# A change to a kernel

A Trainium2 kernel in Tile. Each change is traced through the code before it is run; then its result is given, and at the end why.

## The inputs

From the reference program:

~~~python
kernel_name = 'mk_perceiver_d1_seqx_r8_b6b185'
~~~

The reference program's inputs, by name, type and shape:

~~~text
x: float32 [16, 32, 512]
ctx_4096: float32 [16, 512, 512]
L0_xattn_W_lin1: float32 [64, 256]
L0_xattn_b_lin1: float32 [64]
L0_xattn_W_lin2: float32 [64, 256]
L0_xattn_b_lin2: float32 [64]
L0_xattn_W_conv1: float32 [32, 64]
L0_xattn_W_conv2: float32 [64, 64]
L0_xattn_W_conv3: float32 [32, 128]
L0_attn_norm_w: float32 [512]
L0_attn_in_proj_w: float32 [18560, 512]
L0_attn_conv_w: float32 [10240, 4]
L0_attn_conv_b: float32 [10240]
L0_attn_dt_bias: float32 [128]
L0_attn_A_log: float32 [128]
L0_attn_Dp: float32 [128]
L0_attn_gnorm_w: float32 [8192]
L0_attn_out_proj_w: float32 [512, 8192]
L0_ffn_w1q: float32 [1376, 128]
L0_ffn_a1: float32 [2, 512]
L0_ffn_b1: float32 [1376, 2]
L0_ffn_w3q: float32 [1376, 128]
L0_ffn_a3: float32 [2, 512]
L0_ffn_b3: float32 [1376, 2]
L0_ffn_w2q: float32 [512, 344]
L0_ffn_a2: float32 [2, 1376]
L0_ffn_b2: float32 [512, 2]
~~~

## The kernel

This version passes the check below. Parts that the changes do not touch are left out, as marked.

~~~python
from contextlib import ExitStack
import concourse.bass as bass
import concourse.tile as tile
from concourse import mybir
from concourse.masks import make_identity
from concourse._compat import with_exitstack
F32 = mybir.dt.float32
F16 = mybir.dt.float16
BF16 = mybir.dt.bfloat16
I32 = mybir.dt.int32
AF = mybir.ActivationFunctionType
ALU = mybir.AluOpType
AX = mybir.AxisListType
PSUM = bass.MemoryType.PSUM
DRAM = bass.MemoryType.DRAM
P = 128
B = 16
C = 32
D = 512
NBG = 4
M = 4
K = 10
NG = 12
NGRP = -(-D // NG)
NB = 3
QB = NB * K
NJ = NG // NB
NI = NJ * 4
CB = 3
NCH = -(-NGRP // CB)
CW = CB * NG * K
CN = CB * NG
BITS = 10
EPS = 1e-5
KR = 10
BIG = float(1 << 24)
SM = 1.0 / float(32.0 ** 0.5)
H_M, G_M, SEQ = 128, 8, 32
D_INNER = 8192
NT = D_INNER // P
TG = NT // G_M
HT = 86
NHT = 16
@with_exitstack
def kernel_body(ctx: ExitStack, tc: tile.TileContext, I, out):
    nc = tc.nc
    const = ctx.enter_context(tc.tile_pool(name="const", bufs=1))
    dram = ctx.enter_context(tc.tile_pool(name="dram", bufs=1, space=DRAM))
    id32 = const.tile([P, P], F32, name="id32")
    make_identity(nc, id32)
    ones = const.tile([P, P], F32, name="ones")
    nc.vector.memset(ones, 1.0)
    xt = const.tile([P, NBG, D], F32, name="xt")
    nc.sync.dma_start(out=xt, in_=I["x"].rearrange("(g p) n -> p g n", p=P))
    def rstd_steps(pool, dst, var, k, key):
        t = pool.tile([P, k], F32, tag="rs_t", name=f"rst_{key}")
        nc.vector.tensor_scalar(t, var, EPS, None, ALU.add)
        s = pool.tile([P, k], F32, tag="rs_s", name=f"rss_{key}")
        nc.scalar.activation(s, t, AF.Ln)
        r = pool.tile([P, k], F32, tag="rs_r", name=f"rsr_{key}")
        nc.scalar.activation(r, s, AF.Exp, scale=-0.5)
        yield
        h = pool.tile([P, k], F32, tag="rs_h", name=f"rsh_{key}")
        nc.vector.tensor_tensor(h, r, r, ALU.mult)
        nc.vector.tensor_tensor(h, h, t, ALU.mult)
        nc.vector.tensor_scalar(h, h, -0.5, 1.5, ALU.mult, ALU.add)
        nc.vector.tensor_tensor(dst, r, h, ALU.mult)
    def rstd(*args):
        for _ in rstd_steps(*args):
            pass
    def layernorm_steps(pool, dst, src, key):
        st = pool.tile([P, 6], F32, tag="ln_st", name=f"lnst_{key}")
        nc.vector.bn_stats(st, src)
        mv = pool.tile([P, 2], F32, tag="ln_mv", name=f"lnmv_{key}")
        nc.vector.bn_aggr(mv, st)
        r = pool.tile([P, 1], F32, tag="ln_r", name=f"lnr_{key}")
        yield from rstd_steps(pool, r, mv[:, 1:2], 1, key)
        nc.vector.tensor_scalar(dst, src, mv[:, 0:1], r, ALU.subtract, ALU.mult)
    def layernorm(*args):
        for _ in layernorm_steps(*args):
            pass
    nc.scalar.preload_act_table_set("natural_log_exp_and_others")
    with ExitStack() as cx:
        graph_part(nc, tc, cx, I, dram, id32, ones, xt, layernorm_steps, rstd_steps)
    with ExitStack() as cx:
        scan_part(nc, tc, cx, I, id32, ones, xt, layernorm, rstd)
    with ExitStack() as cx:
        ffn_part(nc, tc, cx, I, id32, xt, layernorm, out)
def node_orders(nc, tc, I, dram, id32):
    own = dram.tile([M * B, KR, D], BF16, name="own")
    others = dram.tile([M * B, KR, D], BF16, name="others")
    with ExitStack() as cx:
        pool = cx.enter_context(tc.tile_pool(name="keys", bufs=1))
        tmp = cx.enter_context(tc.tile_pool(name="keys_tmp", bufs=3))
        ps = cx.enter_context(tc.tile_pool(name="keys_ps", bufs=2, space=PSUM))
        for dst, v, rows in ((own, -1.0, (0, 4)), (others, 1.0, (2, 7))):
            t = pool.tile([M * B, 3, D], BF16, name=f"sign{rows[0]}")
            nc.gpsimd.memset(t, v)
            for r0, n in zip(rows, (2, 3)):
                nc.sync.dma_start(out=dst[:, r0:r0 + n], in_=t[:, :n])
        NX = 3 * B
        X = pool.tile([NX, D], F32, name="X")
        nc.sync.dma_start(out=X, in_=I["coords"])
        mn = pool.tile([NX, 1], F32, name="mn")
        nc.vector.tensor_reduce(mn, X, AX.X, ALU.min)
        mx = pool.tile([NX, 1], F32, name="mx")
        nc.vector.tensor_reduce(mx, X, AX.X, ALU.max)
        rng = pool.tile([NX, 1], F32, name="rng")
        nc.vector.tensor_tensor(rng, mx, mn, ALU.subtract)
        nc.vector.tensor_scalar(rng, rng, 1e-6, None, ALU.add)
        rc = pool.tile([NX, 1], F32, name="rc")
        nc.vector.reciprocal(rc, rng)
        q0 = pool.tile([NX, 1], F32, name="q0")
        nc.vector.tensor_scalar(q0, rc, float(2 ** BITS - 1), None, ALU.mult)
        nrng = pool.tile([NX, 1], F32, name="nrng")
        nc.vector.tensor_scalar(nrng, rng, -1.0, None, ALU.mult)
        top = pool.tile([NX, 1], F32, name="top")
        nc.vector.memset(top, float(2 ** BITS - 1))
        rem = pool.tile([NX, 1], F32, name="rem")
        nc.scalar.activation(rem, q0, AF.Identity, bias=top, scale=nrng)
        scale = pool.tile([NX, 1], F32, name="scale")
        nc.scalar.activation(scale, rem, AF.Identity, bias=q0, scale=rc)
        v = pool.tile([NX, D], F32, name="v")
        nc.vector.tensor_scalar(v, X, mn, scale, ALU.subtract, ALU.mult)
        vi = pool.tile([NX, D], I32, name="vi")
        nc.vector.tensor_copy(vi, v)
        vf = pool.tile([NX, D], F32, name="vf")
        nc.vector.tensor_copy(vf, vi)
        over = pool.tile([NX, D], F32, name="over")
        nc.vector.tensor_tensor(over, vf, v, ALU.is_gt)
        nc.vector.tensor_tensor(vf, vf, over, ALU.subtract)
        nc.vector.tensor_scalar(vf, vf, 0.0, float(2 ** BITS - 1), ALU.max, ALU.min)
        pt = ps.tile([P, 4, NX], F32, tag="pt", name="pt")
        for c in range(4):
            nc.tensor.transpose(pt[:, c, :], vf[:, c * P:(c + 1) * P], id32[:NX, :NX])
        Q = pool.tile([P, 3, 4, B], I32, name="Q")
        nc.vector.tensor_copy(Q.rearrange("p a c b -> p c a b"), pt.rearrange("p c (a b) -> p c a b", a=3))
        N = 4 * B
        XX = pool.tile([P, 3, M, N], I32, name="XX")
        H = [pool.tile([P, 2, N], I32, name=f"H{i}") for i in range(3)]
# ... lines 141 to 147 left out
        def new(key):
            made.append(tmp.tile([P, 2 * N], I32, tag=key, name=f"{key}_{len(made)}"))
            return made[-1]
        def every_bit(src, k):
            m = new("m")
            nc.vector.tensor_scalar(m, src, 31 - k, 31, ALU.logical_shift_left, ALU.arith_shift_right)
            return m
        for k in range(BITS - 1, 0, -1):
            low = (1 << k) - 1
# ... lines 157 to 172 left out
        t = pool.tile([P, 2 * N], I32, name="gray")
# ... lines 174 to 179 left out
        W = M * N
        xx = XX.rearrange("p i m n -> p (i m n)")
        for s, mask in ((16, 0x030000FF), (8, 0x0300F00F), (4, 0x030C30C3), (2, 0x09249249)):
            sp = tmp.tile([P, 3 * W], I32, tag="sp", name=f"sp{s}", bufs=2)
# ... lines 184 to 186 left out
        key = pool.tile([P, W], I32, name="key")
        nc.vector.scalar_tensor_tensor(key, parts[1], 1, parts[2], ALU.logical_shift_left, ALU.bitwise_or)
        nc.vector.scalar_tensor_tensor(key, parts[0], 2, key, ALU.logical_shift_left, ALU.bitwise_or)
        hi = pool.tile([P, W], I32, name="hi")
        nc.vector.tensor_scalar(hi, key, 15, None, ALU.logical_shift_right)
        idx = pool.tile([P, M, 4, B], I32, name="idx")
        nc.gpsimd.iota(idx, pattern=[[0, M], [P, 4], [0, B]], base=0, channel_multiplier=1)
        lo = pool.tile([P, W], I32, name="lo")
        nc.vector.tensor_scalar(lo, key, (1 << 15) - 1, 9, ALU.bitwise_and, ALU.logical_shift_left)
        nc.vector.tensor_tensor(lo, lo, idx.rearrange("p m c b -> p (m c b)"), ALU.bitwise_or)
        keys = []
        for nm, src, scale in (("KH", hi, float(1 << 26)), ("KL", lo, 1.0)):
            t = pool.tile([P, 4, M, B], F32, name=nm)
# ... lines 200 to 204 left out
        for nm, src, n, r0 in (("rh", keys[0], 2, 0), ("rl", keys[1], 3, 4)):
            pr = ps.tile([M * B, D], F32, tag="pr", name=f"p{nm}")
# ... lines 207 to 210 left out
            r = pool.tile([M * B, D], F32, name=nm)
            nc.scalar.copy(r, pr)
            for k in range(n):
                t = pool.tile([M * B, D], BF16, name=f"{nm}{k}")
# ... lines 215 to 220 left out
def graph_part(nc, tc, cx, I, dram, id32, ones, xt, layernorm_steps, rstd_steps):
    gc = cx.enter_context(tc.tile_pool(name="gconst", bufs=1))
    own, others = node_orders(nc, tc, I, dram, id32)
    idb = gc.tile([P, P], BF16, name="idb")
    make_identity(nc, idb)
    id30 = gc.tile([P, QB], F32, name="id30")
# ... lines 227 to 229 left out
    smc = gc.tile([P, 1], F32, name="smc")
    nc.vector.tensor_reduce(smc, id30, AX.X, ALU.add)
    nc.vector.tensor_scalar(smc, smc, SM, None, ALU.mult)
    it2 = gc.tile([P, D], F16, name="it2")
    nc.gpsimd.iota(it2, pattern=[[2, D]], base=-(D - 1), channel_multiplier=0, allow_small_or_imprecise_dtypes=True)
    NQ = NG * K
    mL = gc.tile([P, 4, 32], BF16, name="mL")
    mR = gc.tile([P, NI * QB], BF16, name="mR")
# ... lines 238 to 253 left out
    with tc.tile_pool(name="wprep", bufs=1) as wp, tc.tile_pool(name="wprep_ps", bufs=1, space=PSUM) as wps:
        for L, co in ((1, 32), (2, 64)):
            wa = wp.tile([64, P], F32, name=f"wa{L}")
            nc.sync.dma_start(out=wa, in_=I[f"wlA{L}"])
            wc = wp.tile([64, P], F32, name=f"wc{L}")
            nc.sync.dma_start(out=wc, in_=I[f"wlC{L}"])
            wt = wp.tile([64, co], F32, name=f"wt{L}")
            nc.sync.dma_start(out=wt, in_=I[f"wcT{L}"])
            bl = wp.tile([64, 1], F32, name=f"bl{L}")
            nc.sync.dma_start(out=bl, in_=I[f"bl{L}"])
            npair = co // 32
            pw = wps.tile([P, 4, co], F32, tag="pw", name=f"pw{L}")
            for b in range(4):
# ... lines 267 to 270 left out
            wf = wp.tile([P, 4, co], F32, name=f"wf{L}")
            nc.vector.tensor_copy(wf, pw)
            WA = []
            for k in range(3):
                wk3 = gc.tile([P, 4, 4, co], BF16, name=f"WA{L}_{k}")
                nc.vector.memset(wk3, 0.0)
                for b in range(4):
                    rb = slice(32 * b, 32 * b + 32)
                    nc.vector.tensor_copy(wk3[rb, :, b], wf[rb])
                    if k < 2:
                        nc.vector.tensor_tensor(wf[rb], wf[rb], wk3[rb, :, b], ALU.subtract)
                WA.append(wk3)
            pc = wps.tile([P, co], F32, tag="pc", name=f"pc{L}")
# ... lines 284 to 289 left out
            WC = gc.tile([P, npair, P], F32, name=f"WC{L}")
            nc.vector.memset(WC, 0.0)
            for b in range(4):
                pr, k = divmod(b * co, P)
                nc.vector.tensor_copy(WC[32 * b:32 * b + 32, pr, k:k + co], pc[32 * b:32 * b + 32, :])
            wt4 = wp.tile([64, P], F32, name=f"wtr{L}")
# ... lines 296 to 298 left out
            pb = wps.tile([P, 1], F32, tag="pb", name=f"pb{L}")
            nc.tensor.matmul(pb, lhsT=wt4, rhs=bl, start=True, stop=True)
            HB = gc.tile([P, 1], F32, name=f"HB{L}")
            nc.vector.tensor_copy(HB, pb)
            layers.append((L, co, npair, WA, WC, HB))
        W3 = gc.tile([P, 4, P], F32, name="W3")
        nc.vector.memset(W3, 0.0)
        for b in range(4):
            cols = slice(32 * b, 32 * b + 32)
            for j in range(2):
                nc.sync.dma_start(out=W3[cols, j, cols], in_=I["wc3T"][32 * j:32 * j + 32])
            nc.sync.dma_start(out=W3[64 * (b % 2):64 * (b % 2) + 64, 2 + b // 2, cols], in_=I["wc3T"][64:128])
    keep = cx.enter_context(tc.tile_pool(name="gkeep", bufs=1))
    big = cx.enter_context(tc.tile_pool(name="gbig", bufs=1))
    wk = cx.enter_context(tc.tile_pool(name="gwk", bufs=2))
    sm = cx.enter_context(tc.tile_pool(name="gsm", bufs=3))
    ps_s = cx.enter_context(tc.tile_pool(name="gps_s", bufs=2, space=PSUM))
    ps_2 = cx.enter_context(tc.tile_pool(name="gps_2", bufs=2, space=PSUM))
    ps_1 = cx.enter_context(tc.tile_pool(name="gps_1", bufs=1, space=PSUM))
    rank = keep.tile([P, 4, M, B], F32, name="rank")
    DD = [keep.tile([P, 4, CW + 8], F16, name=f"DD{k}") for k in range(3)]
    DX = [keep.tile([P, 4, 4, CW], F16, name=f"DX{k}") for k in range(3)]
    EN = [keep.tile([P, NI, 32], F32, name=f"EN{k}") for k in range(2)]
    for t in (*DD, *DX, *EN):
        nc.gpsimd.memset(t, 0.0)
    F0 = [keep.tile([P, D], F32, name=f"F0_{g}") for g in range(NBG)]
    F1 = [keep.tile([P, D], F32, name=f"F1_{g}") for g in range(NBG)]
    KS = []
    for k in range(2):
        kl = keep.tile([P, M, D], BF16, name=f"kl{k}")
        kr = keep.tile([P, D], BF16, name=f"kr{k}")
        nc.gpsimd.memset(kl, 0.0)
        nc.gpsimd.memset(kr, 1.0)
        KS.append((kl, kr))
    def load_keys(b):
        kl, kr = KS[b % 2]
        for m in range(M):
            nc.sync.dma_start(out=kr[32 * m:32 * m + KR], in_=others[m * B + b])
            nc.sync.dma_start(out=kl[32 * m:32 * m + KR, m], in_=own[m * B + b])
    def compare(b, c, m):
        kl, kr = KS[b % 2]
        t = ps_1.tile([P, D], F32, tag="misc", bufs=2, name=f"kd{b}_{m}_{c}")
        nc.tensor.matmul(t, lhsT=kl[:, m, c * P:(c + 1) * P], rhs=kr, start=True, stop=True)
        sg = wk.tile([P, D], BF16, tag="sgn", name=f"sgn{b}_{m}_{c}", bufs=1)
        nc.scalar.activation(sg, t, AF.Sign, accum_out=rank[:, c, m, b:b + 1])
    def prep(g, layer):
        L, co, npair, WA, WC, HB = layers[layer]
        key = f"{L}_{g}"
        src = (F0, F1)[layer][g]
        if layer == 0:
            load_keys(4 * g)
            yield from layernorm_steps(sm, src, xt[:, g], f"g{g}")
        dC = dram.tile([P, D], F32, name=f"dC{key}")
        nc.sync.dma_start(out=dC, in_=src)
        pf = ps_1.tile([P, 4, P], F32, tag="misc", bufs=2, name=f"pf{key}")
        for c in range(4):
            nc.tensor.transpose(pf[:, c], src[:, c * P:(c + 1) * P], id32)
        FT = wk.tile([P, 4, P], F32, tag="FT", name=f"FT{key}", bufs=1)
        nc.scalar.copy(FT, pf)
        yield
        F3 = [wk.tile([P, 4, P], BF16, tag=f"F3_{k}", name=f"F3_{k}{key}", bufs=1) for k in range(3)]
        for k in range(3):
            nc.vector.tensor_copy(F3[k], FT)
            if k < 2:
                nc.vector.tensor_tensor(FT, FT, F3[k], ALU.subtract)
                yield
        c16 = wk.tile([P, D], F16, tag="c16", name=f"c16{key}", bufs=1)
        nc.vector.tensor_copy(c16, src)
        yield
        c32 = wk.tile([P, D], F32, tag="c32", name=f"c32{key}", bufs=1)
        nc.vector.tensor_copy(c32, c16)
        yield
        hc = wk.tile([P, npair, D], F32, tag="hc", name=f"hc{key}")
        for pr in range(npair):
            ph = ps_1.tile([P, D], F32, tag="misc", bufs=2, name=f"ph{key}_{pr}")
            nc.tensor.matmul(ph, lhsT=WC[:, pr], rhs=c32, start=True, stop=True)
            nc.scalar.activation(hc[:, pr], ph, AF.Identity, bias=HB)
            yield
        crep = big.tile([P, 4, D], F32, tag="crep", name=f"crep{key}", bufs=2)
        later = []
        def copies():
            for b in range(4):
                for m in range(M):
                    r = 32 * b + 8 * m
                    nc.sync.dma_start(
                        out=crep[r:r + 8], in_=dC[32 * b:32 * b + 32].rearrange("(h c) n -> c h n", h=4)
                    )
        later.append([1, copies])
        def tick():
            for t in list(later):
                t[0] -= 1
                if t[0] <= 0:
                    later.remove(t)
                    t[1]()
        yield
        fs = big.tile([P, 4, D + 4], F32, tag="fs", name=f"fs{key}", bufs=2)
        pend = []
        def place():
            b, c, ohs, pp = pend.pop()
            for m, oh in ohs:
                for k in range(3):
                    nc.tensor.matmul(
                        pp[32 * m:32 * m + 32, :], lhsT=F3[k][:, c, 32 * b:32 * b + 32], rhs=oh,
                        start=(c == 0 and k == 0), stop=(c == 3 and k == 2),
                    )
            if c < 3:
                return
            so = wk.tile([P, D], F32, tag="so", name=f"so{key}_{b}", bufs=2)
            nc.scalar.copy(so, pp)
            dS = dram.tile([P, D], F32, name=f"dS{key}_{b}")
            def store():
                nc.sync.dma_start(out=dS, in_=so)
                later.append([3, spread])
            def spread():
                for m in range(M):
                    r = 32 * b + 8 * m
                    nc.sync.dma_start(
                        out=fs[r:r + 8, :, :D], in_=dS[32 * m:32 * m + 32].rearrange("(h c) n -> c h n", h=4)
                    )
            later.append([2, store])
        for b in range(4):
            if layer == 0:
                for n in range(4 * M):
                    compare(4 * g + b, *divmod(n, M))
                    if pend:
                        place()
                    if n == 8 and b < 3:
                        load_keys(4 * g + b + 1)
                    tick()
                    yield
            pp = None
            for c in range(4):
                ohs = []
                for m in range(M):
                    oh = wk.tile([P, D], BF16, tag="oh", name=f"oh{key}_{b}_{m}_{c}", bufs=8)
                    nc.vector.tensor_scalar(
                        oh, it2, rank[:, c, m, 4 * g + b:4 * g + b + 1], None, ALU.is_equal
                    )
                    ohs.append((m, oh))
                    if m == 1:
                        tick()
                        yield
                if pend:
                    place()
                if c == 0:
                    pp = ps_1.tile([P, D], F32, tag="misc", bufs=2, name=f"pp{key}_{b}")
                pend.append((b, c, ohs, pp))
                tick()
                yield
        place()
        while later:
            tick()
            yield
        nc.vector.tensor_copy(fs[:, :, D:], fs[:, :, D - 1:D].to_broadcast([P, 4, 4]))
        made[key] = (fs, crep, hc)
    def piece(at, ch, slot):
        fs, crep, _ = made[at]
        d = DD[slot][:, :, :CW].rearrange("p h (n j) -> p h n j", j=K)
        n0, n1 = ch * CN, min((ch + 1) * CN, D)
        half = K // 2
        if ch == 0:
            for n in range(half):
                k = n + half + 1
                cen = crep[:, :, n:n + 1]
                nc.gpsimd.tensor_tensor(
                    d[:, :, n, :k], fs[:, :, :k], cen.to_broadcast([P, 4, k]), ALU.subtract
                )
                if k < K:
                    nc.gpsimd.tensor_tensor(
                        d[:, :, n, k:], fs[:, :, k - 1:k].to_broadcast([P, 4, K - k]),
                        cen.to_broadcast([P, 4, K - k]), ALU.subtract,
                    )
        m0 = max(n0, half)
        a = fs[:, :, m0 - half:n1 - half]
        win = bass.AP(a.tensor, a.offset, [*a.ap, (1, K)])
        nc.gpsimd.tensor_tensor(
            d[:, :, m0 - n0:n1 - n0], win,
            crep[:, :, m0:n1].unsqueeze(3).to_broadcast([P, 4, n1 - m0, K]), ALU.subtract,
        )
        for b in range(4):
            rb = slice(32 * b, 32 * b + 32)
            nc.sync.dma_start(out=DX[slot][rb, :, b], in_=DD[slot][rb, :, :CW])
    tails = []
    live = {}
    state = {}
    def begin(at):
        g, layer = order[at]
        L, co, npair, WA, WC, HB = layers[layer]
        key = keys[at]
        per = 4 // npair
        nst = -(-NGRP // per)
        mxo = wk.tile([P, npair, D], F32, tag="mxo", name=f"mxo{key}")
        stats = wk.tile([P, npair, nst, 6], F32, tag="stats", name=f"stats{key}")
        state[at] = key, co, npair, WA, made[key][2], per, mxo, stats
    def at_piece(at, gi):
        ch, r = divmod(gi, CB)
        return (at * NCH + ch) % 3, r * NQ
    def scores(at, gi):
        slot, c1 = at_piece(at, gi)
        d, dx = DD[slot], DX[slot]
        s = ps_s.tile([P, 512], F32, tag="s", name=f"s{at}_{gi}")[:, :NI * QB]
        nc.tensor.matmul(
            s, lhsT=mL.rearrange("p i q -> p (i q)"), rhs=mR, start=True, stop=False, skip_group_check=True
        )
        for j in range(NJ):
            c0 = c1 + j * QB
            for h in range(4):
                rh = slice(32 * h, 32 * h + 32)
                nc.tensor.matmul(
                    s[rh, j * 4 * QB:(j + 1) * 4 * QB].rearrange("p (b q) -> p b q", b=4),
                    lhsT=d[:, h, c0:c0 + 32], rhs=dx[:, h, :, c0:c0 + QB],
                    start=False, stop=(j == NJ - 1), skip_group_check=True,
                )
        live["s", at, gi] = s
    def greatest(at, gi):
        c = sm.tile([P, NI], BF16, tag="c", name=f"c{at}_{gi}")
        nc.vector.tensor_reduce(
            c, live["s", at, gi].rearrange("p (i q) -> p i q", q=QB), AX.X, ALU.max, negate=True
        )
        live["c", at, gi] = c
    def expo(at, gi):
        s, c = live.pop(("s", at, gi)), live.pop(("c", at, gi))
        nc.tensor.matmul(
            s, lhsT=idb, rhs=c.unsqueeze(2).to_broadcast([P, NI, QB]), start=False, stop=True,
            skip_group_check=True,
        )
        e = sm.tile([P, NI, QB], F32, tag="e1", name=f"e1{at}_{gi}", bufs=3)
        nc.scalar.activation(e, s.rearrange("p (i q) -> p i q", q=QB), AF.Exp, scale=smc)
        live["e1", at, gi] = e
    def weights(at, gi):
        e = live.pop(("e1", at, gi))
        z = sm.tile([P, NI], F32, tag="z", name=f"z{at}_{gi}")
        nc.vector.tensor_reduce(z, e, AX.X, ALU.add)
        rz = sm.tile([P, NI], F32, tag="rz", name=f"rz{at}_{gi}")
        nc.vector.reciprocal(rz, z)
        en = EN[(at * NGRP + gi) % 2]
        nc.gpsimd.tensor_tensor(en[:, :, :QB], e, rz.unsqueeze(2).to_broadcast([P, NI, QB]), ALU.mult)
    def turn(at, gi):
        e = sm.tile([P, NI, 32], F32, tag="e2", name=f"e2{at}_{gi}", bufs=2)
        en = EN[(at * NGRP + gi) % 2]
        nc.vector.transpose(e.rearrange("p i q -> p (i q)"), en.rearrange("p i q -> p (i q)"))
        live["e2", at, gi] = e
    def mapped(at, gi):
        key, co, npair, WA = state[at][:4]
        slot, c1 = at_piece(at, gi)
        d = DD[slot]
        us = sm.tile([P, NJ, 4 * co], F32, tag="us", name=f"us{at}_{gi}", bufs=4)
        u = None
        nj = NJ // npair
        for j in range(NJ):
            c0 = c1 + j * QB
            jj = j % nj
            if jj == 0:
                u = ps_2.tile([P, nj, 4 * co], F32, tag="u", name=f"u{at}_{gi}_{j}")
            for k in range(3):
                for h in range(4):
                    rh = slice(32 * h, 32 * h + 32)
                    nc.tensor.matmul(
                        u[rh, jj], lhsT=d[:, h, c0:c0 + 32], rhs=WA[k][:, h].rearrange("p b o -> p (b o)"),
                        start=(jj == 0 and k == 0), stop=(k == 2), skip_group_check=True,
                    )
            if jj == nj - 1:
                nc.scalar.copy(us[:, j - jj:j + 1], u)
        live["us", at, gi] = us
    def outputs(at, gi):
        key, co, npair, WA, hc, per = state[at][:6]
        us, e = live.pop(("us", at, gi)), live.pop(("e2", at, gi))
        slot = gi % per
        if slot == 0:
            live["h", at] = ps_2.tile([P, npair, per * NQ], F32, tag="h", name=f"h{at}_{gi}")
        h = live["h", at]
        for j in range(NJ):
            for b in range(4):
                pr, r = divmod(b * co, P)
                q0 = slot * NQ + j * QB
                nc.tensor.matmul(
                    h[r:r + co, pr, q0:q0 + QB], lhsT=us[:, j, b * co:(b + 1) * co],
                    rhs=e[:, 4 * j + b, :QB], start=True, stop=True,
                )
        if slot == per - 1 or gi == NGRP - 1:
            live["full", at, gi] = h
    def reduce(at, gi):
        key, co, npair, WA, hc, per, mxo, stats = state[at]
        h = live.pop(("full", at, gi), None)
        if h is None:
            return
        f0 = (gi - gi % per) * NG
        nn = min((gi + 1) * NG, D) - f0
        hs = sm.tile([P, npair, per * NG, K], F32, tag="hs", name=f"hs{at}_{gi}", bufs=1)
        nc.vector.tensor_tensor(
            hs[:, :, :nn], h[:, :, :nn * K].rearrange("p r (n j) -> p r n j", j=K),
            hc[:, :, f0:f0 + nn].unsqueeze(3).to_broadcast([P, npair, nn, K]), ALU.add,
        )
        nc.vector.tensor_reduce(mxo[:, :, f0:f0 + nn], hs[:, :, :nn], AX.X, ALU.max)
        for pr in range(npair):
            nc.vector.bn_stats(stats[:, pr, gi // per], hs[:, pr, :nn].rearrange("p n j -> p (n j)"))
        if gi == NGRP - 1:
            tails.append(end(at))
    def end(at):
        g, layer = order[at]
        key, co, npair, WA, hc, per, mxo, stats = state.pop(at)
        res = []
        for pr in range(npair):
            mv = sm.tile([P, 2], F32, tag="mv", name=f"mv{key}_{pr}")
            nc.vector.bn_aggr(mv, stats[:, pr].rearrange("p k s -> p (k s)"))
            r = sm.tile([P, 1], F32, tag="hr", name=f"hr{key}_{pr}")
            yield from rstd_steps(sm, r, mv[:, 1:2], 1, f"h{key}_{pr}")
            dst = F1[g] if layer == 0 else wk.tile([P, D], F32, tag=f"F2_{pr}", name=f"F2_{key}_{pr}", bufs=1)
            yield from lrelu_norm(dst, mxo[:, pr], mv[:, 0:1], r, f"{key}_{pr}")
            res.append(dst)
        if layer == 1:
            yield from finish(g, res)
    def lrelu_norm(dst, src, mean, r, key):
        t = wk.tile([P, D], F32, tag="lr", name=f"lr{key}", bufs=1)
        nc.vector.tensor_scalar(t, src, mean, r, ALU.subtract, ALU.mult)
        yield
        nc.vector.scalar_tensor_tensor(dst, t, 0.2, t, ALU.mult, ALU.max)
        yield
    def finish(g, F2):
        p3 = ps_1.tile([P, D], F32, tag="misc", bufs=2, name=f"p3_{g}")
        for j, f in enumerate((F0[g], F1[g], *F2)):
            nc.tensor.matmul(p3, lhsT=W3[:, j], rhs=f, start=(j == 0), stop=(j == 3))
        h3 = wk.tile([P, D], F32, tag="h3", name=f"h3_{g}", bufs=1)
        nc.scalar.copy(h3, p3)
        yield
        n3 = wk.tile([P, D], F32, tag="n3", name=f"n3_{g}", bufs=1)
        yield from layernorm_steps(sm, n3, h3, f"f{g}")
        yield
        nc.vector.scalar_tensor_tensor(n3, n3, 0.2, n3, ALU.mult, ALU.max)
        nc.vector.tensor_tensor(xt[:, g], xt[:, g], n3, ALU.add)
    made = {}
    order = [(0, 0), (1, 0), (0, 1), (1, 1), (2, 0), (3, 0), (2, 1), (3, 1)]
    keys = [f"{layers[layer][0]}_{g}" for g, layer in order]
    for _ in prep(*order[0]):
        pass
    for ch in range(2):
        piece(keys[0], ch, ch)
    def goes_on(at, part):
        if tails:
            if next(tails[0], tails) is tails:
                tails.pop()
            return
        if at + 1 >= len(order) or part <= 0:
            return
        if at + 1 not in ahead:
            ahead[at + 1] = [prep(*order[at + 1]), 0, 113 if order[at + 1][1] == 0 else 47]
        a = ahead[at + 1]
        while a[1] < a[2] * part:
            next(a[0], None)
            a[1] += 1
    ahead = {}
    blocks = [(at, gi) for at in range(len(order)) for gi in range(NGRP)]
    with tc.manual_schedule():
        for it in range(len(blocks) + 4):
            def do(step, lag):
                if 0 <= it - lag < len(blocks):
                    step(*blocks[it - lag])
            at, gi = blocks[it] if it < len(blocks) else (len(order), 0)
            if gi == 0 and it < len(blocks):
                begin(at)
            part = (gi - 6) / (NGRP - 12)
            do(expo, 1)
            do(turn, 3)
            do(scores, 0)
            do(reduce, 4)
            goes_on(at, part)
            do(greatest, 0)
            do(mapped, 0)
            do(weights, 1)
            do(outputs, 3)
            goes_on(at, part + 0.5 / (NGRP - 12))
            if it < len(blocks) and gi % CB == 0:
                p = at * NCH + gi // CB + 2
                to, ch = divmod(p, NCH)
                if to < len(order):
                    if ch == 0:
                        for _ in ahead[to][0]:
                            pass
                    piece(keys[to], ch, p % 3)
        for t in tails:
            for _ in t:
                pass
def scan_part(nc, tc, cx, I, id32, ones, xt, layernorm, rstd):
    sc = cx.enter_context(tc.tile_pool(name="sconst", bufs=1))
    wk = cx.enter_context(tc.tile_pool(name="swk", bufs=2))
    sm = cx.enter_context(tc.tile_pool(name="ssm", bufs=3))
    wpool = cx.enter_context(tc.tile_pool(name="sw", bufs=4))
    ps_p = cx.enter_context(tc.tile_pool(name="sps_p", bufs=2, space=PSUM))
    ps_m = cx.enter_context(tc.tile_pool(name="sps_m", bufs=2, space=PSUM))
    ps_y = cx.enter_context(tc.tile_pool(name="sps_y", bufs=2, space=PSUM))
    ps_o = cx.enter_context(tc.tile_pool(name="sps_o", bufs=2, space=PSUM))
    def load(name, shape):
        t = sc.tile(shape, F32, name=f"t_{name}")
        nc.sync.dma_start(out=t, in_=I[name])
        return t
    nw = load("norm_w", [P, 4])
    cw = load("conv_w", [P, 80, 4])
# ... lines 696 to 698 left out
    def bcast(name):
        t = sc.tile([P, H_M], F32, name=f"t_{name}")
        nc.sync.dma_start(out=t, in_=I[name].partition_broadcast(P))
        return t
    dtb = bcast("dt_bias")
    al = bcast("A_log")
    le = sc.tile([P, P], F32, name="le")
    gt = sc.tile([P, P], F32, name="gt")
# ... lines 707 to 714 left out
    hT = sc.tile([P, 4, D], F32, name="hT")
    u = sc.tile([P, 4, D], F32, name="u")
    for q in range(4):
        layernorm(sm, u[:, q], xt[:, q], f"s{q}")
        nc.gpsimd.tensor_tensor(xt[:, q], xt[:, q], u[:, q], ALU.add)
        sq = wk.tile([P, D], F32, tag="usq", name=f"usq{q}")
        ms = sm.tile([P, 1], F32, tag="ms", name=f"ms{q}")
        nc.scalar.activation(sq, u[:, q], AF.Square, accum_out=ms)
        nc.vector.tensor_scalar(ms, ms, 1.0 / D, None, ALU.mult)
        r = sm.tile([P, 1], F32, tag="msr", name=f"msr{q}")
        rstd(sm, r, ms, 1, f"ms{q}")
        nc.vector.tensor_scalar(u[:, q], u[:, q], r, None, ALU.mult)
    for k in range(4):
        pt = ps_m.tile([P, 4, P], F32, tag="m", name=f"pt{k}")
        for q in range(4):
            nc.tensor.transpose(pt[:, q], u[:, q, k * P:(k + 1) * P], id32)
        nc.vector.tensor_scalar(hT[:, k], pt.rearrange("p q t -> p (q t)"), nw[:, k:k + 1], None, ALU.mult)
    def project(t, tag):
        w = wpool.tile([P, 4, P], F32, tag="win", name=f"win{tag}", bufs=6)
        nc.sync.dma_start(out=w, in_=I["in_proj"][t])
        pp = ps_p.tile([P, D], F32, tag="p", name=f"pp{tag}")
        for k in range(4):
            nc.tensor.matmul(pp, lhsT=w[:, k], rhs=hT[:, k], start=(k == 0), stop=(k == 3))
        return pp
    def convolve(dst, t, tag):
        pp = project(NT + t, f"c{tag}")
        y = wk.tile([P, B, SEQ], F32, tag="cy", name=f"cy{tag}", bufs=3)
        nc.scalar.activation(
            y.rearrange("p b s -> p (b s)"), pp, AF.Identity, bias=cb[:, t:t + 1], scale=cw[:, t, 3:4]
        )
        pv = pp.rearrange("p (b s) -> p b s", b=B)
        for sh in (1, 2, 3):
            nc.vector.scalar_tensor_tensor(
                y[:, :, sh:], pv[:, :, :SEQ - sh], cw[:, t, 3 - sh:4 - sh], y[:, :, sh:], ALU.mult, ALU.add
            )
        nc.scalar.activation(dst, y.rearrange("p b s -> p (b s)"), AF.Silu)
    wdt = wpool.tile([P, 4, P], F32, tag="win", name="wdt", bufs=6)
    nc.sync.dma_start(out=wdt, in_=I["in_proj"][2 * NT + 16])
    pd = ps_m.tile([P, 4, H_M], F32, tag="m", name="pd")
    for q in range(4):
# ... lines 755 to 758 left out
    dt = sc.tile([P, 4, H_M], F32, name="dt")
    dA = sc.tile([P, 4, H_M], F32, name="dA")
    with tc.tile_pool(name="soft", bufs=1) as sp:
        xd = sp.tile([P, 4, H_M], F32, name="xd")
        nc.vector.tensor_tensor(xd, pd, dtb.unsqueeze(1).to_broadcast([P, 4, H_M]), ALU.add)
        ab = sp.tile([P, 4, H_M], F32, name="ab")
        nc.scalar.activation(ab, xd, AF.Abs)
        e = sp.tile([P, 4, H_M], F32, name="e")
        nc.scalar.activation(e, ab, AF.Exp, scale=-1.0)
        s = sp.tile([P, 4, H_M], F32, name="s")
        nc.vector.tensor_scalar(s, e, 2.0, None, ALU.add)
        nc.vector.reciprocal(s, s)
        nc.vector.tensor_tensor(s, s, e, ALU.mult)
        s2 = sp.tile([P, 4, H_M], F32, name="s2")
        nc.vector.tensor_tensor(s2, s, s, ALU.mult)
        acc = sp.tile([P, 4, H_M], F32, name="acc")
        nc.vector.tensor_scalar(acc, s2, 2.0 / 17.0, None, ALU.mult)
        for n in range(15, 2, -2):
            nc.vector.scalar_tensor_tensor(acc, acc, 2.0 / n, s2, ALU.add, ALU.mult)
        nc.vector.scalar_tensor_tensor(acc, acc, 2.0, s, ALU.add, ALU.mult)
        nc.vector.scalar_tensor_tensor(dt, xd, 0.0, acc, ALU.max, ALU.add)
        ea = sp.tile([P, H_M], F32, name="ea")
        nc.scalar.activation(ea, al, AF.Exp)
# ... lines 782 to 784 left out
    CB = sc.tile([P, G_M, 4, P], F32, name="CB")
    with tc.tile_pool(name="bc", bufs=2) as bp:
        for g in range(G_M):
            Bg = bp.tile([P, D], F32, tag="Bg", name=f"Bg{g}")
            convolve(Bg, NT + g, f"B{g}")
            Cg = bp.tile([P, D], F32, tag="Cg", name=f"Cg{g}")
            convolve(Cg, NT + G_M + g, f"C{g}")
            pc = ps_m.tile([P, 4, P], F32, tag="m", name=f"pcb{g}")
            for q in range(4):
                tq = slice(q * P, (q + 1) * P)
                nc.tensor.matmul(pc[:, q], lhsT=Bg[:, tq], rhs=Cg[:, tq], start=True, stop=True)
            nc.vector.tensor_tensor(CB[:, g], pc, le.unsqueeze(1).to_broadcast([P, 4, P]), ALU.mult)
    big = cx.enter_context(tc.tile_pool(name="sbig", bufs=2))
    def inner(g):
        gs = big.tile([P, TG, D], F32, tag="gs", name=f"gs{g}")
        hid = big.tile([P, TG, D], F32, tag="hid", name=f"hid{g}")
        for i in range(TG):
            t = g * TG + i
            pg = project(t, f"g{t}")
            nc.scalar.activation(gs[:, i], pg, AF.Silu)
            convolve(hid[:, i], t, f"h{t}")
        return gs, hid
    def mix(g, gs, hid):
        ssq = wk.tile([P, D], F32, tag="ssq", name=f"ssq{g}")
        for i in range(TG):
            t = g * TG + i
            pt = ps_m.tile([P, 4, P], F32, tag="m", name=f"pht{t}")
            for q in range(4):
                nc.tensor.transpose(pt[:, q], hid[:, i, q * P:(q + 1) * P], id32)
            hd = sm.tile([P, 4, 2, 64], F32, tag="hd", name=f"hd{t}")
# ... lines 815 to 818 left out
            py = ps_y.tile([P, 4, P], F32, tag="y", name=f"py{t}")
            for j in range(2):
                h = 2 * t + j
                lw = sm.tile([P, 4, P], F32, tag="lw", name=f"lw{h}")
# ... lines 823 to 826 left out
                pl = ps_m.tile([P, 4, P], F32, tag="m", name=f"pl{h}")
                for q in range(4):
                    nc.tensor.matmul(pl[:, q], lhsT=lw[:, q], rhs=le, start=True, stop=True)
                el = sm.tile([P, 4, P], F32, tag="el", name=f"el{h}")
# ... lines 831 to 841 left out
            else:
                sq = wk.tile([P, D], F32, tag="sq", name=f"sq{t}")
# ... lines 844 to 847 left out
    def close(g, gs, ssq):
        pn = ps_y.tile([P, 4], F32, tag="y", name=f"pn{g}")
        for q in range(4):
            nc.tensor.matmul(pn[:, q:q + 1], lhsT=ssq[:, q * P:(q + 1) * P], rhs=ones[:, 0:1], start=True, stop=True)
        mean = sm.tile([P, 4], F32, tag="gm", name=f"gm{g}")
        nc.vector.tensor_scalar(mean, pn, 1.0 / (TG * P), None, ALU.mult)
        rs = sm.tile([P, 4], F32, tag="gr", name=f"gr{g}")
        rstd(sm, rs, mean, 4, f"gn{g}")
        wo = []
        for i in range(TG):
            w = wpool.tile([P, D], F32, tag="wo", name=f"wo{g}_{i}", bufs=TG + 2)
            nc.sync.dma_start(out=w, in_=I["out_proj"][g * TG + i])
            wo.append(w)
        for q in range(4):
            po = ps_o.tile([P, D], F32, tag="o", name=f"po{g}_{q}")
# ... lines 863 to 873 left out
def ffn_part(nc, tc, cx, I, id32, xt, layernorm, out):
    fc = cx.enter_context(tc.tile_pool(name="fconst", bufs=1))
    wk = cx.enter_context(tc.tile_pool(name="fwk", bufs=2))
    sm = cx.enter_context(tc.tile_pool(name="fsm", bufs=3))
    ps = cx.enter_context(tc.tile_pool(name="fps", bufs=2, space=PSUM))
    ps1 = cx.enter_context(tc.tile_pool(name="fps1", bufs=1, space=PSUM))
    NH = HT * NHT
# ... lines 881 to 884 left out
    ):
        w[name] = fc.tile(shape, F32, name=f"f_{name}")
        nc.sync.dma_start(out=w[name], in_=I[name])
    v = fc.tile([P, 4, D], F32, name="v")
    for q in range(4):
        layernorm(sm, v[:, q], xt[:, q], f"ff{q}")
    vT = fc.tile([P, 4, D], F32, name="vT")
    for k in range(4):
        pt = ps.tile([P, 4, P], F32, tag="t", name=f"fpt{k}")
# ... lines 894 to 896 left out
    vs = fc.tile([P, D], F32, name="vs")
# ... lines 898 to 901 left out
    for n in ("1", "3"):
        pa = ps1.tile([2, D], F32, tag="lo", name=f"pa{n}")
        for k in range(4):
            nc.tensor.matmul(pa, lhsT=w[f"a{n}T"][:, k], rhs=vT[:, k], start=(k == 0), stop=(k == 3))
        low[n] = fc.tile([2, D], F32, name=f"low{n}")
        nc.vector.tensor_scalar(low[n], pa, 0.5, None, ALU.mult)
    gsum = fc.tile([HT, 4, D], F32, name="gsum")
    pa2 = ps1.tile([2, D], F32, tag="lo2", name="pa2")
    for t in range(NHT):
        cols = slice(t * HT, (t + 1) * HT)
        pp = {}
        for n in ("1", "3"):
            pp[n] = ps.tile([HT, D], F32, tag=f"p{n}", name=f"fp{n}_{t}")
            nc.tensor.matmul(pp[n], lhsT=w[f"w{n}T"][:, cols], rhs=vs, start=True, stop=False)
            nc.tensor.matmul(pp[n], lhsT=w[f"b{n}T"][:, cols], rhs=low[n], start=False, stop=True)
        sg = wk.tile([HT, D], F32, tag="sg", name=f"sg{t}")
        nc.scalar.activation(sg, pp["1"], AF.Silu)
        r = t % 4
        gt = gsum[:, r] if t < 4 else wk.tile([HT, D], F32, tag="gt", name=f"gt{t}")
# ... lines 921 to 924 left out
    low2 = fc.tile([2, D], F32, name="low2")
    nc.vector.tensor_scalar(low2, pa2, 0.5, None, ALU.mult)
    for q in range(4):
        tq = slice(q * P, (q + 1) * P)
        po = ps.tile([P, D], F32, tag="t", name=f"fpo{q}")
# ... lines 930 to 932 left out
        o = wk.tile([P, D], F32, tag="fo", name=f"fo{q}")
# ... lines 934 to 942 left out
        at = [perm.index(m) for m in range(M)]
# ... lines 944 to 966 left out
def kernel(**inputs):
# ... lines 968 to 971 left out
    aps = {
        k: nc.dram_tensor(f"in_{k}", v.shape, mybir.dt.from_np(v.dtype), kind="ExternalInput").ap()
        for k, v in arrays.items()
    }
    out = nc.dram_tensor("out", (B * C, D), F32, kind="ExternalOutput").ap()
# ... lines 977 to 981 left out
~~~

## The check

Each version is built for the chip and then run in the instruction-level simulator with its race detector on. The run must end, and the outputs must be finite and agree with the reference within bounds. A version can fail by a data race, a semaphore race, a deadlock, NaN or inf, wrong values, a read of memory that it has not written, or a refusal by the build. The simulator fills memory that was never written with NaN and refuses most reads of bytes that still belong to an earlier tile. Tile gives a tile its slot at its first write; tiles of one tag take their slots in the order in which the code first writes them, while other ready work may be reordered; a deadlock over slots is found when the kernel is built.

## Change 1, to the kernel above

~~~diff
--- before.py
+++ after.py
@@ -41,6 +41,8 @@
 TG = NT // G_M
 HT = 86
 NHT = 16
+LEAD = 5
+PREP = 45
 @with_exitstack
 def kernel_body(ctx: ExitStack, tc: tile.TileContext, I, out):
     nc = tc.nc
@@ -341,12 +343,23 @@
         nc.tensor.matmul(t, lhsT=kl[:, m, c * P:(c + 1) * P], rhs=kr, start=True, stop=True)
         sg = wk.tile([P, D], BF16, tag="sgn", name=f"sgn{b}_{m}_{c}", bufs=1)
         nc.scalar.activation(sg, t, AF.Sign, accum_out=rank[:, c, m, b:b + 1])
+    ranked = [0]
+    def rank_step():
+        n = ranked[0]
+        if n == 4 * M * B:
+            return
+        b, k = divmod(n, 4 * M)
+        if n == 0:
+            load_keys(0)
+        compare(b, *divmod(k, M))
+        if k == 4 and b + 1 < B:
+            load_keys(b + 1)
+        ranked[0] += 1
     def prep(g, layer):
         L, co, npair, WA, WC, HB = layers[layer]
         key = f"{L}_{g}"
         src = (F0, F1)[layer][g]
         if layer == 0:
-            load_keys(4 * g)
             yield from layernorm_steps(sm, src, xt[:, g], f"g{g}")
         dC = dram.tile([P, D], F32, name=f"dC{key}")
         nc.sync.dma_start(out=dC, in_=src)
@@ -417,15 +430,8 @@
                     )
             later.append([2, store])
         for b in range(4):
-            if layer == 0:
-                for n in range(4 * M):
-                    compare(4 * g + b, *divmod(n, M))
-                    if pend:
-                        place()
-                    if n == 8 and b < 3:
-                        load_keys(4 * g + b + 1)
-                    tick()
-                    yield
+            while ranked[0] < 4 * M * (4 * g + b + 1):
+                yield False
             pp = None
             for c in range(4):
                 ohs = []
@@ -441,7 +447,7 @@
                 if pend:
                     place()
                 if c == 0:
-                    pp = ps_1.tile([P, D], F32, tag="misc", bufs=2, name=f"pp{key}_{b}")
+                    pp = ps_1.tile([P, D], F32, tag="pp", name=f"pp{key}_{b}")
                 pend.append((b, c, ohs, pp))
                 tick()
                 yield
@@ -451,12 +457,13 @@
             yield
         nc.vector.tensor_copy(fs[:, :, D:], fs[:, :, D - 1:D].to_broadcast([P, 4, 4]))
         made[key] = (fs, crep, hc)
-    def piece(at, ch, slot):
+    def differences(at, ch, r, slot):
         fs, crep, _ = made[at]
         d = DD[slot][:, :, :CW].rearrange("p h (n j) -> p h n j", j=K)
-        n0, n1 = ch * CN, min((ch + 1) * CN, D)
+        n0, first = ch * CN, ch * CN + r * NG
+        n1 = min(first + NG, D)
         half = K // 2
-        if ch == 0:
+        if first == 0:
             for n in range(half):
                 k = n + half + 1
                 cen = crep[:, :, n:n + 1]
@@ -468,16 +475,17 @@
                         d[:, :, n, k:], fs[:, :, k - 1:k].to_broadcast([P, 4, K - k]),
                         cen.to_broadcast([P, 4, K - k]), ALU.subtract,
                     )
-        m0 = max(n0, half)
+        m0 = max(first, half)
         a = fs[:, :, m0 - half:n1 - half]
         win = bass.AP(a.tensor, a.offset, [*a.ap, (1, K)])
         nc.gpsimd.tensor_tensor(
             d[:, :, m0 - n0:n1 - n0], win,
             crep[:, :, m0:n1].unsqueeze(3).to_broadcast([P, 4, n1 - m0, K]), ALU.subtract,
         )
-        for b in range(4):
-            rb = slice(32 * b, 32 * b + 32)
-            nc.sync.dma_start(out=DX[slot][rb, :, b], in_=DD[slot][rb, :, :CW])
+        if n1 == D or r == CB - 1:
+            for b in range(4):
+                rb = slice(32 * b, 32 * b + 32)
+                nc.sync.dma_start(out=DX[slot][rb, :, b], in_=DD[slot][rb, :, :CW])
     tails = []
     live = {}
     state = {}
@@ -525,10 +533,13 @@
         e = sm.tile([P, NI, QB], F32, tag="e1", name=f"e1{at}_{gi}", bufs=3)
         nc.scalar.activation(e, s.rearrange("p (i q) -> p i q", q=QB), AF.Exp, scale=smc)
         live["e1", at, gi] = e
-    def weights(at, gi):
+    def sums(at, gi):
         e = live.pop(("e1", at, gi))
         z = sm.tile([P, NI], F32, tag="z", name=f"z{at}_{gi}")
         nc.vector.tensor_reduce(z, e, AX.X, ALU.add)
+        live["z", at, gi] = e, z
+    def shares(at, gi):
+        e, z = live.pop(("z", at, gi))
         rz = sm.tile([P, NI], F32, tag="rz", name=f"rz{at}_{gi}")
         nc.vector.reciprocal(rz, z)
         en = EN[(at * NGRP + gi) % 2]
@@ -565,7 +576,7 @@
         us, e = live.pop(("us", at, gi)), live.pop(("e2", at, gi))
         slot = gi % per
         if slot == 0:
-            live["h", at] = ps_2.tile([P, npair, per * NQ], F32, tag="h", name=f"h{at}_{gi}")
+            live["h", at] = ps_1.tile([P, npair, per * NQ], F32, tag="h", name=f"h{at}_{gi}")
         h = live["h", at]
         for j in range(NJ):
             for b in range(4):
@@ -629,23 +640,27 @@
     made = {}
     order = [(0, 0), (1, 0), (0, 1), (1, 1), (2, 0), (3, 0), (2, 1), (3, 1)]
     keys = [f"{layers[layer][0]}_{g}" for g, layer in order]
-    for _ in prep(*order[0]):
-        pass
-    for ch in range(2):
-        piece(keys[0], ch, ch)
-    def goes_on(at, part):
+    for done in prep(*order[0]):
+        if done is False:
+            rank_step()
+    for gi in range(LEAD):
+        differences(keys[0], *divmod(gi, CB), gi // CB)
+    def steps(at, gi):
         if tails:
             if next(tails[0], tails) is tails:
                 tails.pop()
             return
-        if at + 1 >= len(order) or part <= 0:
+        if at + 1 >= len(order):
             return
         if at + 1 not in ahead:
-            ahead[at + 1] = [prep(*order[at + 1]), 0, 113 if order[at + 1][1] == 0 else 47]
+            if at > 0 and gi < 4:
+                return
+            ahead[at + 1] = [prep(*order[at + 1]), PREP]
         a = ahead[at + 1]
-        while a[1] < a[2] * part:
-            next(a[0], None)
-            a[1] += 1
+        for _ in range(2 if a[1] > NGRP - LEAD - 1 - gi else 1):
+            if next(a[0], None) is False:
+                break
+            a[1] -= 1
     ahead = {}
     blocks = [(at, gi) for at in range(len(order)) for gi in range(NGRP)]
     with tc.manual_schedule():
@@ -656,25 +671,26 @@
             at, gi = blocks[it] if it < len(blocks) else (len(order), 0)
             if gi == 0 and it < len(blocks):
                 begin(at)
-            part = (gi - 6) / (NGRP - 12)
             do(expo, 1)
             do(turn, 3)
             do(scores, 0)
             do(reduce, 4)
-            goes_on(at, part)
+            rank_step()
             do(greatest, 0)
             do(mapped, 0)
-            do(weights, 1)
+            do(sums, 1)
+            steps(at, gi)
+            do(shares, 1)
+            if ranked[0] < 8 * 4 * M:
+                rank_step()
             do(outputs, 3)
-            goes_on(at, part + 0.5 / (NGRP - 12))
-            if it < len(blocks) and gi % CB == 0:
-                p = at * NCH + gi // CB + 2
-                to, ch = divmod(p, NCH)
-                if to < len(order):
-                    if ch == 0:
-                        for _ in ahead[to][0]:
-                            pass
-                    piece(keys[to], ch, p % 3)
+            if it + LEAD < len(blocks):
+                to, g2 = blocks[it + LEAD]
+                ch, r = divmod(g2, CB)
+                if g2 == 0:
+                    for _ in ahead[to][0]:
+                        pass
+                differences(keys[to], ch, r, (to * NCH + ch) % 3)
         for t in tails:
             for _ in t:
                 pass
~~~

### Trace

1. The diff, hunk by hunk.
 - Constants `LEAD = 5`, `PREP = 45`.
 - `rank_step` drives `compare` and `load_keys` from a counter; it touches `KS`, `rank`, PSUM tag `misc`, tag `sgn`.
 - `prep` drops its key load and compare loop, and yields `False` until enough is ranked.
 - `pp` moves from tag `misc` to its own tag `pp`, one buffer.
 - `piece` becomes `differences`, one group of 12 nodes at a time into `DD`, with the `DX` DMAs at the chunk's end.
 - `weights` splits into `sums` and `shares`, passing `z` through `live`.
 - `h` moves from `ps_2` (2 buffers) to `ps_1` (1 buffer).
 - The prologue, pacing (`steps`) and main loop order change.

2. PSUM space. `s` takes 2 banks and `u` 2. `ps_1` holds `misc` 2, `pp` 1, `h` 1. The total is 8 of 8 banks. `h` is 480 floats for either layer (1×4×120 or 2×2×120), 1920 bytes, so one bank. `u` is 512 floats, one bank. It fits exactly. No SBUF tag is added.

3. Can `h` live with one buffer? `outputs` runs at lag 3, `reduce` at lag 4. With per=4, group 3 fills `h` at it=6; `do(reduce, 4)` reads it at it=7, before `do(outputs, 3)` for group 4 first writes the new tile. At the end of a layer block, gi=42 counts as full, is written at it=45 and reduced at it=46 before the next block's group 0. Every last read precedes the next first write in code order, so no slot cycle arises.

4. Can `pp` live with one buffer? Batch b's last `place` (c=3) runs at batch b+1, c=0, and ends with `nc.scalar.copy(so, pp)`. The new `pp` is written only by a later `place`. While `prep` waits on `yield False`, the pending entry merely stays. `oh` has 8 slots: 4 pending plus 4 new, freed by `place` before the next four. The `start` flags are per 32-partition quadrant in a bank now owned by `pp` alone; the Trainium skill's PSUM page states that a start clears only the bank's quadrants written, so m=1 does not disturb m=0.

5. Does everything in `misc` get consumed at once? `compare` is matmul then Sign; `pf`, `ph`, `p3` are each followed by their copy before any yield. Two buffers suffice.

6. Rank ordering. n=0 loads keys 0; batch b at k=4 loads b+1 into `KS[(b+1)%2]`, last read by `compare(b-1, ...)`, already issued. First trip: b=0 uses KS[0], loads KS[1]. At b=15 the guard `b + 1 < B` stops loading. `divmod(k, M)` gives (c, m) as the old loop did. Column 4g+b of `rank` is read by the `is_equal` ops only after `ranked[0] >= 16*(4g+b+1)`, so each of its 16 entries has been written.

7. Could `for _ in ahead[to][0]: pass` spin for ever on `False`? The prologue ranks 64. The loop ranks two per trip up to 128: after it=31 ranked is 128. `prep(1,0)` needs 128 and is drained at it=38. From then one per trip: 192 after it=95, 256 after it=159. `prep(2,0)` runs in block 3 (it≥129) and needs 192; `prep(3,0)` runs from it=172 and needs 256. Layer-1 preps need at most what their layer-0 counterparts had. The drain always terminates. Is `ahead[to]` present? It is drained at gi=38, and created at gi=4 or after the tail, which takes about a dozen trips.

8. `F1` before its read. `prep(0,1)` reads `F1[0]`, written by `end(0)`. That tail is appended in `reduce` at gi=3 of block 1, and `steps` advances tails first and returns. `if at > 0 and gi < 4: return` bars creation earlier. Thus the dC DMA and transposes come after the tail is exhausted. The same holds for `F1[1]` in block 2.

9. `hc` has two buffers. Block at-1's last `reduce` is at gi=3 of block at; a third `hc` can first be written from gi=4. This closes by one trip. `crep` and `fs` of at-1 are last read at gi=37 of block at-1, well before prep at+1. `mxo` and `stats` are first written by `reduce` of their own block, long after the tail of two blocks back.

10. `differences` bounds. First: first=0, the five edge nodes, then m0=5, window fs[0:7]+9, max index 15. Middle: ch=1, r=2: n0=36, first=60, writes d[24:36]. Last: ch=14, r=0: first=504, n1=512, writes d[0:8], window starts 499..506, max 515 < 516. The tail columns 512..515 are filled at the end of `prep`. Its `n1 == D` sends the final `DX` copies, so the one-group chunk is not missed.

11. Slot timing for `DD`. Prologue writes groups 0–4 to slots 0,0,0,1,1; it=0 writes group 5 in slot 1 and issues DX[1], which scores(3) needs at it=3. Tightest reuse: the next block's ch0 shares the slot of chunk 12 (groups 36–38), as 15 is a multiple of 3. Its first write is at it=38, at the bottom, after `do(scores, 0)` and `do(mapped, 0)` of group 38. Next, group 46 reuses chunk 13 at it=41, after group 41's reads. Group 49 reuses chunk 14 at it=44, after it=42. No live difference is overwritten.

12. Are two overhanging columns a hazard? `lhsT=d[:, h, c0:c0 + 32]` at j=3 reads columns 120–121 past its group. They hold the next group's or older data, or the memset zeros: always written and finite. The rows they make are 30 and 31; `smc` is built from `id30`, whose lines are left out. In `outputs` those `us` rows meet `e` rows from `EN` columns 30–31, which stay zero from the memset. In chunk 14 stale columns reach only nodes beyond `nn`, which `reduce` excludes.

13. DX timing: the chunk's DX DMA is issued at the bottom of trip g-3 for the chunk's first group g; scores(g) follows three trips later. DX slot reuse comes after the old readers: for ch0 of the next block it is at it=40, past group 38. Tile orders these by access.

14. `sums`/`shares`: `z` is written, then read in the same trip, with `steps` between; prep uses other tags. `EN` parity: `turn` (it-3) precedes `shares` (it-1) in the trip. `e1` is popped once and carried in `live["z"]`. `rs_*` values held over a yield meet no rival generator, since prep at+1 is finished before the next tail starts.

15. DMA chain in `prep`: `copies` fires at the first tick, `store` two ticks after the copy to `so`, `spread` three after that; `while later` drains them before the `fs` edge copy. `so` has two buffers and `store` comes within the next batch. Missing ticks during `yield False` only postpone. The end: for it≥344, `steps(8, 0)` returns unless a tail exists, and the last tail is drained after the loop.

16. Weighing. No fault was found. The riskiest new accesses are the group-43 write into the slot of chunk 12 at it=38, closed by `differences` standing after `do(mapped, 0)`, and the single `h` buffer, closed by `do(reduce, 4)` standing before `do(outputs, 3)`. The arithmetic is unchanged. The forecast is that the version passes.

Verdict before the run: it passes the check (chance of passing: 88 in 100).

### Result

The version passed the check.

## Why change 1 passed

A near version read memory that it had not written, or went out of bounds:

~~~text
RuntimeError: Attempt to read data for sbuf tensor F1_0_747 (id: 198) accessed memory that's uninitialized
~~~

From that version to this one:

~~~diff
--- before.py
+++ after.py
@@ -646,5 +646,5 @@
     for gi in range(LEAD):
         differences(keys[0], *divmod(gi, CB), gi // CB)
-    def steps(at, slots):
+    def steps(at, gi):
         if tails:
             if next(tails[0], tails) is tails:
@@ -654,7 +654,9 @@
             return
         if at + 1 not in ahead:
+            if at > 0 and gi < 4:
+                return
             ahead[at + 1] = [prep(*order[at + 1]), PREP]
         a = ahead[at + 1]
-        for _ in range(2 if a[1] > slots else 1):
+        for _ in range(2 if a[1] > NGRP - LEAD - 1 - gi else 1):
             if next(a[0], None) is False:
                 break
@@ -678,5 +680,5 @@
             do(mapped, 0)
             do(sums, 1)
-            steps(at, NGRP - LEAD - 1 - gi)
+            steps(at, gi)
             do(shares, 1)
             if ranked[0] < 8 * 4 * M:
~~~

Block 0's tail is the only writer of `F1[0]`. `reduce` appends it at group 42 (it=46), which is gi=3 of block 1. In block 1, `steps` also prepares `order[2]`, which is `(0, 1)`, and its `src` is `F1[0]`. At gi 0 to 2 `tails` is still empty, so the tail check cannot hold that preparation back.

The line that does is `if at > 0 and gi < 4:` followed by `return`. At gi=3 `do(reduce, 4)` has already run and the tail takes the step. That tail needs four calls (gi 3 to 6), so `prep(0, 1)` starts at gi=7, after `lrelu_norm` has written `F1[0]`. Block 0 needs no guard, because `prep(1, 0)` reads `xt`.

The near version lacks the guard and creates the generator at gi=0 of block 1. Its first action on `src`, `nc.sync.dma_start(out=dC, in_=src)`, is traced before any write. The message names `F1_0` as uninitialized; which of the early reads tripped is not named, likely this DMA. The message and the differing lines together fix the rule: code order must put a tile's write before its read, since among the accesses of one tile Tile adds waits only against those already traced. The pacing expression is unchanged in value: `slots` was `NGRP - LEAD - 1 - gi`.

On a chip. No chip run of this version is shown, and a pass in the simulator leaves that open.

The trace in hindsight. Step 8 decided it, naming the `gi < 4` guard and the tails-first return. Step 16 ranked other accesses as riskiest.

Step 7, "about a dozen trips": a layer-0 tail takes 4 calls, a layer-1 tail 10. "Created at gi=4" never happens: block 0 creates its generator at gi=0, and every later block has a tail from gi=3, so creation comes at gi=7 after a layer-0 tail and at gi=13 after a layer-1 tail.

Step 9, "closes by one trip": the layer-0 tail holds `steps` through gi=6, so a third `hc` cannot come before gi=7.

Step 13, "at the bottom of trip g-3": this fails for chunk 14, whose only group is 42 and whose DMA is issued at it=37, five trips ahead, and for chunk 0 of block 0, issued before the loop.

The pass settles the slot cycles of `h` and `pp` and the drain. Step 12 leans on the left-out lines that build `id30`, and its masking of stale columns on those that build `mR`.

To carry over. When a generator that prepares later work is allowed to start earlier, find the trip in which its source's last write is traced. Check that an empty queue of pending writers is not mistaken for a finished one.
